# A change to a kernel

A Trainium2 kernel in raw Bass. Each change is traced through the code before it is run; then its result is given, and at the end why.

## The inputs

From the reference program:

~~~python
kernel_name = 'mk_xattn_ffn_d1_seqx_r4_7fadb3'
~~~

The reference program's inputs, by name, type and shape:

~~~text
x: float32 [4, 512, 512]
ctx_2048: float32 [4, 512, 512]
itok_BxS_0_1023: int32 [4, 512]
L0_xattn_W_kvc: float32 [512, 128]
L0_xattn_W_dq: float32 [512, 192]
L0_xattn_W_uq: float32 [192, 2048]
L0_xattn_W_qr: float32 [192, 1024]
L0_xattn_W_uk: float32 [128, 2048]
L0_xattn_W_kr: float32 [128, 64]
L0_xattn_W_uv: float32 [128, 2048]
L0_xattn_W_o: float32 [2048, 512]
L0_ffn_gate_w: float32 [2048, 512]
L0_ffn_gate_b: float32 [2048]
L0_ffn_val_w: float32 [2048, 512]
L0_ffn_val_b: float32 [2048]
L0_ffn_out_w: float32 [512, 2048]
L0_ffn_out_b: float32 [512]
~~~

## The kernel

This version passes the check below. Parts that the changes do not touch are left out, as marked.

~~~python
from contextlib import ExitStack
import numpy as np
import concourse.bass as bass
from concourse import mybir
ALU = mybir.AluOpType
ACT = mybir.ActivationFunctionType
AX = mybir.AxisListType
F32 = mybir.dt.float32
BF16 = mybir.dt.bfloat16
I32 = mybir.dt.int32
U32 = mybir.dt.uint32
P = 128
BATCH, LQ, LK, DM = 4, 512, 512, 512
H, HD, ROPE, KVC, QC = 16, 128, 64, 128, 192
HID = 2048
LOOKBACK = 8
NEG = -1e30
EPS = 1e-5
SCALE = float(1.0 / np.sqrt(HD + ROPE).astype(np.float32))
MAGIC = 12582912.0
TOK = BATCH * LQ
T = TOK // P
KD = DM // P
NG = 4
GH = H // NG
FC = 4
FK = HID // P
NM = 3
WCOL = DM * HID // P
WCH = 8
WC = WCOL // WCH
def wait(eng, sem, value):
    if not (isinstance(value, int) and value <= 0):
        eng.wait_ge(sem, value)
def build(nc, x, ctxT, itok, itokT, cs, cosn, sinn, wkvc, wdq, uqT, ukT, uvT, wo, qr, kr, gate, val, outw,
          gate_b, val_b, out_b, y):
    WMAX = LK // P
    ctx = ExitStack()
    with ctx:
        def sb(name, shape, dt=F32):
            return ctx.enter_context(nc.sbuf_tensor(name, shape, dt))
        def sem(name):
            return ctx.enter_context(nc.semaphore(name))
        bank = [ctx.enter_context(nc.psum_tensor(f"bank{n}", [P, 512], F32)) for n in range(8)]
# ... lines 45 to 78 left out
        seg_lo = {1: sb("seg_lo1", [P, T]), WMAX: sb("seg_lo4", [P, T])}
        asum = sb("asum", [P, NM, WCH])
        asum1 = sb("asum1", [P, NM])
        gam = sb("gam", [P, NM])
        thr = sb("thr", [P, NM])
        nthr = sb("nthr", [P, NM])
        xf = x_all[:, :, :].rearrange("p t n -> p (t n)")
        seg_r = xf[:, 0:2048].bitcast(I32)
# ... lines 87 to 89 left out
        lrow_i = xf[:, 6656:7168].bitcast(I32)
        tern = sb("tern", [P, NM, WCOL], BF16)
        ternf = tern[:, :, :].rearrange("p m c -> p (m c)").bitcast(F32)
        wo_sb = ternf[:, 0:8192].rearrange("p (h n) -> p h n", h=H)
# ... lines 94 to 97 left out
        tern_o = tern[:, 2, :].rearrange("p (k n) -> p k n", k=FK)
        stage = sb("stage", [P, NM, WC])
        uqT_sb = stage[:, :, :].rearrange("p m c -> p (m c)").rearrange("p (h n) -> p h n", h=H)
        vo = sb("vo", [P, H, DM])
# ... lines 102 to 128 left out
        def key_windows(W):
            KW, HU = W * P, GH // W
            kwin = win[:, 0:KW]
            krz = win[:, KW:3 * KW].rearrange("p (n k) -> p n k", n=2)
            kvwin = win[:, 3 * KW:4 * KW].rearrange("p (w n) -> p w n", w=W)
            wide = win[:, 2 * LK:4 * LK].rearrange("p (r j n) -> p r j n", r=2, j=GH)
            ol = [wide[:, n, :, :] if W == 1 else ol_few[:, n:n + 1, :] for n in range(2)]
            return kwin, krz, kvwin, ol
# ... lines 137 to 156 left out
        tmpb = sb("tmpb", [P, WC], BF16)
# ... lines 158 to 162 left out
        names = """const_ld seg_ld ctx_ld0 ctx_ld1 ctx_ld2 ctx_ld3 kvw_ld uw_ld vow_ld x0_ld x_ld qw_ld cs_ld st_ld bias_ld stored
# ... lines 164 to 167 left out
            win_ready bn_done aggr_done veps_done xn_ready exp_done pt_ready ql_ready kv_ready
            xnT_ready qc_ready p_ready qr_ready rstd_ready sums_done tern_lt tern_done
            asum_red gam_ps gam_ready gam_a gam_b
            bn2 aggr2 veps2 rstd2 xn2 gx2 gxc2 rx2 sx2 xr2 xq_ready dx2 sgv_ready xt2 xqT_ready gate_ps val_ps
            g_ready v_ready th_ready t_ready h_ready mh_part mh_done gh_done rh_done sh_done hr_done
            hq_ready tr_done hqT_ready o_done so_ready xb_ready y_ready""".split()
        S = {n: sem(n) for n in names}
        block = ctx.enter_context(nc.Block())
        @block.sync
        def _(sp):
# ... lines 178 to 191 left out
            def pieces(c):
                for m, w in enumerate((gate, val, outw)):
                    sp.dma_start(stage[:, m, :], w[bass.ds(c, 1)].rearrange("o p n -> (o p) n")).then_inc(S["st_ld"], 16)
            sp.wait_ge(S["uqk_ps"], NG)
            pieces(0)
            with sp.Fori(1, WCH) as i:
                sp.wait_ge(S["sums_done"], NM * i)
                pieces(i)
            sp.wait_ge(S["sums_done"], NM * WCH)
            pieces(0)
            with sp.Fori(WCH + 1, T - 1) as i:
                sp.wait_ge(S["tern_done"], NM * (i - WCH))
                pieces(i - WCH)
            sp.wait_ge(S["tern_done"], NM * (T - 1 - WCH))
            pieces(WCH - 1)
            sp.wait_ge(S["ql_done"], T * NG)
# ... lines 208 to 212 left out
        def _(pe):
# ... lines 214 to 255 left out
            def phase1(W):
                NU, HU, KW = NG * W, GH // W, W * P
                kwin, krz, kvwin, ol = key_windows(W)
                mask = mask4[:, 0:KW]
                def turn_x(i):
                    wait(pe, S["kv_ready"], i)
                    pe.wait_ge(S["xn_ready"], i + 1)
                    for k in range(KD):
                        mm = nc.tensor.transpose(ps_prep[:, k * P:(k + 1) * P], xn[:, k * P:(k + 1) * P], identf[:, :])
                    mm.then_inc(S["xt_done"], 1)
                def latent_q(i):
                    pe.wait_ge(S["xnT_ready"], i + 1)
                    pe.wait_ge(S["cs_ld"], (i + 1) * 16)
                    for j in range(2):
                        for k in range(KD):
                            nc.tensor.matmul(ps_prep[:, j * P:(j + 1) * P], wdq_sb[:, k, j * P:(j + 1) * P], xnT[:, k, :],
                                             start=(k == 0), stop=(k == KD - 1))
                    nc.tensor.transpose(ps_prep[:, 2 * P:3 * P], cs_sb[:, 0:P], identf[:, :])
                    nc.tensor.transpose(ps_prep[:, 3 * P:4 * P], cs_sb[:, P:2 * P], identf[:, :]).then_inc(S["qc_done"], 1)
                def turn_keys(i):
                    pe.wait_ge(S["qc_ready"], i + 1)
                    for w in range(W):
                        mm = nc.tensor.transpose(ps_prep[:, w * P:(w + 1) * P], kwin[:, w * P:(w + 1) * P], identf[:, :])
                    mm.then_inc(S["kt_done"], 1)
                def project(i, g):
                    G = i * NG + g
# ... lines 282 to 297 left out
                def scores(i, u):
                    U, g, s = i * NU + u, u // W, u % W
                    G = i * NG + g
# ... lines 301 to 315 left out
                def turn_probs(U, r):
                    pe.wait_ge(S["p_ready"], U + 1)
                    wait(pe, S["pt_ready"], U)
                    for k in range(4):
                        mm = nc.tensor.transpose(ps_pt[:, k * P:(k + 1) * P], pr[r][:, k * P:(k + 1) * P], identf[:, :])
                    mm.then_inc(S["pt_done"], 1)
                def mix(U, i):
                    pe.wait_ge(S["pt_ready"], U + 1)
                    pe.wait_ge(S["kv_ready"], i + 1)
                    wait(pe, S["ol_ready"], U)
                    for w in range(W):
                        mm = nc.tensor.matmul(ps_ol[:, 0:HU * P], kvwin[:, w, :],
                                              pt_sb[:, :].rearrange("p (j w n) -> p j w n", j=HU, w=W)[:, :, w, :],
                                              start=(w == 0), stop=(w == W - 1))
                    mm.then_inc(S["pv_done"], 1)
                def out_proj(U, i, u):
                    pe.wait_ge(S["ol_ready"], U + 1)
                    if u == 0:
                        wait(pe, S["out_added"], i)
                    for j in range(HU):
                        h = u * HU + j
                        mm = nc.tensor.matmul(ps_out[:, :], ol[u % 2][:, j, :], vo[:, h, :],
                                              start=(h == 0), stop=(h == H - 1))
                    mm.then_inc(S["op_done"], 1)
                def tile(i, first=False, last=False):
                    for u in range(NU):
                        U, g = i * NU + u, u // W
                        scores(i, u)
                        if not (first and u == 0):
                            turn_probs(U - 1, (u - 1) % 2)
                        if u == 0:
                            turn_keys(i)
                        if u % W == 0:
                            if g < NG - 1:
                                project(i, g + 1)
                            elif not last:
                                project(i + 1, 0)
                            if g == 1 and not last:
                                turn_x(i + 1)
                            if g == 2 and not last:
                                latent_q(i + 1)
                        if not (first and u == 0):
                            mix(U - 1, i if u else i - 1)
                        if not (first and u <= 1):
                            out_proj(U - 2, i if u > 1 else i - 1, (u - 2) % NU)
                pe.wait_ge(S["qw_ld"], 32)
                pe.wait_ge(S["uqk_ev"], 2 * NG)
                turn_x(0)
                latent_q(0)
                pe.wait_ge(S["vo_ev"], H)
                project(0, 0)
                tile(0, first=True)
                with pe.Fori(1, WCH) as i:
                    tile(i)
                pe.wait_ge(S["asum_red"], 1)
                pe.wait_ge(S["qc_ready"], WCH + 1)
                nc.tensor.matmul(ps_prep[:, 0:NM], ones[:, :], asum1[:, :], start=True, stop=True).then_inc(S["gam_ps"], 1)
                pe.wait_ge(S["gam_a"], 1)
                with pe.Fori(WCH, T - 1) as i:
                    tile(i)
                tile(T - 1, last=True)
                U = T * NU
                turn_probs(U - 1, (NU - 1) % 2)
                mix(U - 1, T - 1)
                out_proj(U - 2, T - 1, NU - 2)
                out_proj(U - 1, T - 1, NU - 1)
                pe.wait_ge(S["sub_done"], T * NU)
                pe.wait_ge(S["ol_ready"], T * NU)
                pe.wait_ge(S["out_added"], T)
            pe.wait_ge(S["flag_ready"], 1)
            spread = pe.value_load(flag_i[0:1, 0:1], min_val=0, max_val=4 * T)
            with pe.If(spread.eq(0)):
                phase1(1)
            with pe.Else():
                phase1(WMAX)
            def turn_xq(t):
                pe.wait_ge(S["xq_ready"], t + 1)
                wait(pe, S["xqT_ready"], t)
                for k in range(KD):
                    mm = nc.tensor.transpose(ps_xt[:, 0:256].bitcast(BF16)[:, k * P:(k + 1) * P], xq[:, k * P:(k + 1) * P], identb[:, :])
                mm.then_inc(S["xt2"], 1)
            def gate_val(t, c):
                C = t * FC + c
                if c == 0:
                    pe.wait_ge(S["xqT_ready"], t + 1)
                wait(pe, S["g_ready"], C - 1)
                for k in range(KD):
                    mm = nc.tensor.matmul(ps_g[c % 2][:, :], xqT[:, k, :], tern_g[:, k, c * 512:(c + 1) * 512],
                                          start=(k == 0), stop=(k == KD - 1))
                mm.then_inc(S["gate_ps"], 1)
                wait(pe, S["v_ready"], C - 1)
                for k in range(KD):
                    mm = nc.tensor.matmul(ps_v[c % 2][:, :], xqT[:, k, :], tern_v[:, k, c * 512:(c + 1) * 512],
                                          start=(k == 0), stop=(k == KD - 1))
                mm.then_inc(S["val_ps"], 1)
            def turn_h(t):
                pe.wait_ge(S["hq_ready"], t + 1)
                for j in range(4):
                    wait(pe, S["hqT_ready"], 4 * t + max(j - 1, 0))
                    for k in range(4):
                        mm = nc.tensor.transpose(ps_tr[j % 2][:, 0:256].bitcast(BF16)[:, k * P:(k + 1) * P],
                                                 hq[:, (4 * j + k) * P:(4 * j + k + 1) * P], identb[:, :])
                    mm.then_inc(S["tr_done"], 1)
            def down(t):
                wait(pe, S["y_ready"], t)
                for k in range(FK):
                    if k % 4 == 0:
                        pe.wait_ge(S["hqT_ready"], 4 * t + k // 4 + 1)
                    mm = nc.tensor.matmul(ps_o[:, :], hqT[:, k, :], tern_o[:, k, :], start=(k == 0), stop=(k == FK - 1))
                mm.then_inc(S["o_done"], 1)
            def ffn(t, first=False, last=False):
                gate_val(t, 0)
                gate_val(t, 1)
                if not first:
                    turn_h(t - 1)
                gate_val(t, 2)
                if not first:
                    down(t - 1)
                gate_val(t, 3)
                if not last:
                    turn_xq(t + 1)
            pe.wait_ge(S["tern_done"], NM * WCH)
            turn_xq(0)
            ffn(0, first=True)
            with pe.Fori(1, T - 1) as t:
                ffn(t)
            ffn(T - 1, last=True)
            turn_h(T - 1)
            down(T - 1)
        @block.scalar
        def _(act):
            for g in range(NG):
                act.wait_ge(S["uqk_ps"], g + 1)
                half = 64 * (g // 2)
                nc.scalar.copy(uqk1[:, g * GH:(g + 1) * GH, :], ps_qa[:, :].rearrange("p (h n) -> p h n", h=GH)).then_inc(S["uqk_ev"], 1)
                nc.scalar.copy(uqk2[half:half + 64, (g % 2) * GH:(g % 2 + 1) * GH, :],
                               ps_qb[half:half + 64, :].rearrange("p (h n) -> p h n", h=GH)).then_inc(S["uqk_ev"], 1)
            act.wait_ge(S["kv_ps"], BATCH)
            for h in range(H):
                act.wait_ge(S["vo_ps"], h + 1)
                nc.scalar.copy(vo[:, h, :], (ps_qa if h % 2 == 0 else ps_qb)[:, :]).then_inc(S["vo_ev"], 1)
            def phase1(W):
                NU, HU, KW = NG * W, GH // W, W * P
                kvwin = key_windows(W)[2]
                def xT_out(i):
                    act.wait_ge(S["xt_done"], i + 1)
                    wait(act, S["qc_done"], i)
                    nc.scalar.copy(xnT[:, :, :], ps_prep[:, :].rearrange("p (k n) -> p k n", k=KD)).then_inc(S["xnT_ready"], 1)
                def q_out(i):
                    act.wait_ge(S["qc_done"], i + 1)
                    wait(act, S["ql_done"], i * NG)
                    wait(act, S["qr_done"], i * NG)
                    wait(act, S["rope_ab"], i * NG)
                    nc.scalar.copy(qcs[:, 0, :], ps_prep[:, 0:P])
                    nc.scalar.copy(qcs[0:64, 1, :], ps_prep[0:64, P:2 * P])
                    nc.scalar.copy(qcs[64:P, 2, :], ps_prep[64:P, P:2 * P])
                    nc.scalar.copy(qcs[:, 3:5, :], ps_prep[:, 2 * P:4 * P].rearrange("p (k n) -> p k n", k=2)).then_inc(S["qc_ready"], 1)
                def keys_out(i):
                    act.wait_ge(S["kt_done"], i + 1)
                    wait(act, S["pv_done"], i * NU)
                    nc.scalar.copy(kvwin[:, :, :], ps_prep[:, 0:KW].rearrange("p (w n) -> p w n", w=W)).then_inc(S["kv_ready"], 1)
                def ql_out(i, g):
                    G = i * NG + g
                    act.wait_ge(S["ql_done"], G + 1)
                    wait(act, S["sc_done"], (G - 1) * W)
                    nc.scalar.copy(ql[g % 2][:, :, :], ps_qa[:, :].rearrange("p (h n) -> p h n", h=GH)).then_inc(S["ql_ready"], 1)
                def probsT_out(U):
                    act.wait_ge(S["pt_done"], U + 1)
                    wait(act, S["pv_done"], U)
                    nc.scalar.copy(pt_sb[:, :], ps_pt[:, :]).then_inc(S["pt_ready"], 1)
                def tile(i, first=False, last=False, sums=False):
                    for u in range(NU):
                        U, g = i * NU + u, u // W
                        if not (first and u == 0):
                            probsT_out(U - 1)
                        act.wait_ge(S["sub_done"], U + 1)
                        nc.scalar.activation(pr[u % 2], pr[u % 2], ACT.Exp, scale=SCALE).then_inc(S["exp_done"], 1)
                        if u % W == 0:
                            if g < NG - 1:
                                ql_out(i, g + 1)
                            elif not last:
                                ql_out(i + 1, 0)
                            if g == 1 and not last:
                                xT_out(i + 1)
                            if g == 2 and not last:
                                q_out(i + 1)
                            if g == 3 and sums:
                                act.wait_ge(S["st_ld"], (i + 1) * 16 * NM)
                                for m in range(NM):
                                    nc.scalar.activation(stage[:, m, :], stage[:, m, :], ACT.Abs,
                                                         accum_out=asum[:, m, bass.ds(i, 1)]).then_inc(S["sums_done"], 1)
                        if u == 0:
                            keys_out(i)
                act.wait_ge(S["zeros"], 1)
                xT_out(0)
                q_out(0)
                ql_out(0, 0)
                tile(0, first=True, sums=True)
                with act.Fori(1, WCH) as i:
                    tile(i, sums=True)
                with act.Fori(WCH, T - 1) as i:
                    tile(i)
                tile(T - 1, last=True)
                probsT_out(T * NU - 1)
            act.wait_ge(S["flag_ready"], 1)
            spread = act.value_load(flag_i[0:1, 0:1], min_val=0, max_val=4 * T)
            with act.If(spread.eq(0)):
                phase1(1)
            with act.Else():
                phase1(WMAX)
            def xqT_out(t):
                act.wait_ge(S["xt2"], t + 1)
                wait(act, S["val_ps"], t * FC)
                nc.scalar.copy(xqT, ps_xt[:, 0:256].bitcast(BF16).rearrange("p (k n) -> p k n", k=KD)).then_inc(S["xqT_ready"], 1)
            def tanh(t, c):
                C = t * FC + c
                act.wait_ge(S["g_ready"], C + 1)
                wait(act, S["h_ready"], C - 1)
                nc.scalar.activation(th_sb[c % 2], g_sb[c % 2], ACT.Tanh, scale=0.5).then_inc(S["th_ready"], 1)
            def hT_out(t):
                for j in range(4):
                    act.wait_ge(S["tr_done"], 4 * t + j + 1)
                    wait(act, S["o_done"], t)
                    nc.scalar.copy(hqT[:, 4 * j:4 * j + 4, :],
                                   ps_tr[j % 2][:, 0:256].bitcast(BF16).rearrange("p (k n) -> p k n", k=4)).then_inc(S["hqT_ready"], 1)
            def hq_out(t):
                act.wait_ge(S["hr_done"], t + 1)
                wait(act, S["tr_done"], 4 * t)
                nc.scalar.activation(hq, h_sb, ACT.Copy, bias=-MAGIC).then_inc(S["hq_ready"], 1)
            def ffn(t, first=False, last=False):
                tanh(t, 0)
                tanh(t, 1)
                if not first:
                    hT_out(t - 1)
                tanh(t, 2)
                tanh(t, 3)
                if not last:
                    xqT_out(t + 1)
                hq_out(t)
            xqT_out(0)
            ffn(0, first=True)
            with act.Fori(1, T - 1) as t:
                ffn(t)
            ffn(T - 1, last=True)
            hT_out(T - 1)
        @block.gpsimd
        def _(pool):
            nc.gpsimd.memset(identf[:, :], 0.0).then_inc(S["pool_const"], 1)
            nc.gpsimd.memset(sel[:, :, :], 0.0).then_inc(S["pool_const"], 1)
            nc.gpsimd.iota(gpos_i[:, :], pattern=[[P, T]], base=0, channel_multiplier=1)
            nc.gpsimd.iota(lpos_i[:, :], pattern=[[0, BATCH], [P, 4]], base=0, channel_multiplier=1)
            nc.gpsimd.iota(bpos_i[:, :], pattern=[[LQ, BATCH], [0, 4]], base=0, channel_multiplier=0)
            nc.gpsimd.iota(lrow_i, pattern=[[1, LQ]], base=0, channel_multiplier=0)
            nc.gpsimd.iota(iota_i, pattern=[[1, LK]], base=0, channel_multiplier=0).then_inc(S["pool_const"], 1)
            pool.wait_ge(S["pool_const"], 3)
            nc.gpsimd.affine_select(out=identf[:, :], in_=identf[:, :], compare_op=ALU.not_equal, fill=1.0, base=0,
                                    pattern=[[-1, P]], channel_multiplier=1).then_inc(S["pool_const"], 1)
            for n in range(2):
                nc.gpsimd.affine_select(out=sel[:, n, :], in_=sel[:, n, :], compare_op=ALU.not_equal, fill=1.0,
                                        base=-n * (P - 1), pattern=[[0, P]], channel_multiplier=1).then_inc(S["pool_const"], 1)
            nc.gpsimd.memset(ones[:, :], 1.0)
            nc.gpsimd.memset(mhalf[:, :], -0.5)
            nc.gpsimd.memset(win[:, :], 0.0)
            nc.gpsimd.memset(qcs[:, :, :], 0.0).then_inc(S["zeros"], 1)
            def gather_x(t):
                nc.gpsimd.indirect_dma_start(x_all[:, t, :], None, x, bass.IndirectOffsetOnAxis(ap=idx[:, t:t + 1].bitcast(U32), axis=0)) \
                    .then_inc(S["x_ld" if t else "x0_ld"], 16)
            def gather_cs(i):
                wait(pool, S["qc_done"], i)
                nc.gpsimd.tensor_copy(idx_cs[:, :], idx_b[:, bass.ds(i, 1)]).then_inc(S["cs_idx"], 1)
                pool.wait_ge(S["cs_idx"], i + 1)
                nc.gpsimd.tensor_tensor(carry_p[:, :], mhalf[:, :], mhalf[:, :], ALU.add)
                nc.gpsimd.indirect_dma_start(cs_sb[:, :], None, cs, bass.IndirectOffsetOnAxis(ap=idx_cs[:, :].bitcast(U32), axis=0)) \
                    .then_inc(S["cs_ld"], 16)
            pool.wait_ge(S["idx_ready"], 1)
            gather_x(0)
            gather_cs(0)
            for t in range(1, T):
                gather_x(t)
            def inv_std(i, veps, done):
                pool.wait_ge(veps, i + 1)
                nc.gpsimd.tensor_tensor(rstd[:, :], ve[:, :], mhalf[:, :], ALU.pow).then_inc(done, 1)
            def phase1(W):
                NU, HU, KW = NG * W, GH // W, W * P
                rc = [r[:, 0:HU] for r in rc4]
                def rope_add(i, g):
                    G = i * NG + g
                    pool.wait_ge(S["rope_ab"], G + 1)
                    wait(pool, S["sc_done"], (G - 1) * W)
                    nc.gpsimd.tensor_tensor(qrt[g % 2][:, :, :], tA[:, :, :], tB[:, :, :], ALU.add).then_inc(S["qr_ready"], 1)
                def tile(i, last=False):
                    for u in range(NU):
                        U, g = i * NU + u, u // W
                        pool.wait_ge(S["rec_done"], U + 1)
                        p3 = pr[u % 2].rearrange("p (j n) -> p j n", j=HU)
                        nc.gpsimd.tensor_tensor(p3, p3, rc[u % 2][:, :].unsqueeze(2).to_broadcast([P, HU, KW]),
                                                ALU.mult).then_inc(S["p_ready"], 1)
                        if u % W == 0:
                            if g < NG - 1:
                                rope_add(i, g + 1)
                            elif not last:
                                rope_add(i + 1, 0)
                        if u == 0 and not last:
                            inv_std(i + 1, S["veps_done"], S["rstd_ready"])
                            gather_cs(i + 1)
                inv_std(0, S["veps_done"], S["rstd_ready"])
                rope_add(0, 0)
                with pool.Fori(0, T - 1) as i:
                    tile(i)
                tile(T - 1, last=True)
            pool.wait_ge(S["flag_ready"], 1)
            spread = pool.value_load(flag_i[0:1, 0:1], min_val=0, max_val=4 * T)
            with pool.If(spread.eq(0)):
                phase1(1)
            with pool.Else():
                phase1(WMAX)
            def hidden(t, c):
                C = t * FC + c
                pool.wait_ge(S["t_ready"], C + 1)
                pool.wait_ge(S["v_ready"], C + 1)
                wait(pool, S["hq_ready"], t)
                nc.gpsimd.tensor_tensor(h_sb[:, c * 512:(c + 1) * 512], th_sb[c % 2], v_sb[c % 2], ALU.mult).then_inc(S["h_ready"], 1)
            def x_bias(t):
                xt = x_all[:, bass.ds(t, 1), :].rearrange("p o n -> p (o n)")
                nc.gpsimd.tensor_tensor(xt, xt, ob_sb, ALU.add).then_inc(S["xb_ready"], 1)
            def scatter_y(t):
                pool.wait_ge(S["y_ready"], t + 1)
                wait(pool, S["stored"], t * 16)
                nc.gpsimd.tensor_copy(idx_y[:, :], idx[:, bass.ds(t, 1)]).then_inc(S["y_idx"], 1)
                pool.wait_ge(S["y_idx"], t + 1)
                nc.gpsimd.tensor_tensor(carry_p[:, :], mhalf[:, :], mhalf[:, :], ALU.add)
                nc.gpsimd.indirect_dma_start(y, bass.IndirectOffsetOnAxis(ap=idx_y[:, :].bitcast(U32), axis=0),
                                             y_sb, None).then_inc(S["stored"], 16)
            def ffn(t, first=False, last=False):
                for c in range(FC):
                    if c == 2:
                        if not last:
                            inv_std(t + 1, S["veps2"], S["rstd2"])
                        pool.wait_ge(S["xn2"], t + 1)
                        x_bias(t)
                    hidden(t, c)
                if not first:
                    scatter_y(t - 1)
            inv_std(0, S["veps2"], S["rstd2"])
            pool.wait_ge(S["bias_ld"], 48)
            ffn(0, first=True)
            with pool.Fori(1, T - 1) as t:
                ffn(t)
            ffn(T - 1, last=True)
            scatter_y(T - 1)
            pool.wait_ge(S["stored"], 16 * T)
        @block.vector
        def _(dve):
            dve.wait_ge(S["pool_const"], 4)
            nc.vector.tensor_copy(iota[:, :], iota_i)
            nc.vector.tensor_copy(identb[:, :], identf[:, :])
            nc.vector.tensor_copy(bpos[:, :], bpos_i[:, :])
            nc.vector.tensor_copy(val_c[:, :, 0], gpos_i[:, :])
            dve.wait_ge(S["seg_ld"], 32)
            step = [0]
            def stepped(ins):
                ins.then_inc(S["sort_step"], 1)
                step[0] += 1
                dve.wait_ge(S["sort_step"], step[0])
            stepped(nc.vector.tensor_scalar(val_c[:, :, 1], seg_i[:, :], -1.0, float(LK + LOOKBACK), ALU.max, ALU.min))
            stepped(nc.vector.scalar_tensor_tensor(out=key_c[:, :], in0=val_c[:, :, 1], scalar=float(LQ), in1=lpos_i[:, :],
                                                   op0=ALU.mult, op1=ALU.add))
            stepped(nc.vector.tensor_scalar(key_r, seg_r, -1.0, float(LK + LOOKBACK), ALU.max, ALU.min))
            stepped(nc.vector.scalar_tensor_tensor(out=key_r.rearrange("p (b n) -> p b n", b=BATCH),
                                                   in0=key_r.rearrange("p (b n) -> p b n", b=BATCH), scalar=float(LQ),
                                                   in1=lrow_i.unsqueeze(1).to_broadcast([P, BATCH, LQ]),
                                                   op0=ALU.mult, op1=ALU.add))
            dve.wait_ge(S["const_ld"], 32)
            for b in range(BATCH):
                kb = slice(b * LK, (b + 1) * LK)
                for q in range(4):
                    t = 4 * b + q
                    stepped(nc.vector.tensor_scalar(sort_junk, key_r[:, b * LQ:(b + 1) * LQ], key_c[:, t:t + 1], None,
                                                    ALU.is_lt, ALU.add, accum_out=rank[:, t:t + 1]))
                wait(dve, S["perm_ps"], b)
                for q in range(4):
# ... lines 697 to 719 left out
            stepped(nc.vector.tensor_tensor(bad[:, 3, :], bad[:, 3, :], base[:, :], ALU.subtract))
            stepped(nc.vector.tensor_scalar(bad[:, 2, :], bad[:, 3, :], float(P - 1), None, ALU.is_gt))
            stepped(nc.vector.tensor_reduce(flag[:, :], bad[:, 0:3, :], AX.XY, ALU.add))
            nc.vector.tensor_tensor(off_i[:, :], base[:, :], bpos[:, :], ALU.add)
            stepped(nc.vector.tensor_tensor(seg_hi[1][:, :], seg_s[:, :], base[:, :], ALU.subtract))
            nc.vector.tensor_scalar(seg_lo[1][:, :], seg_hi[1][:, :], -float(LOOKBACK), None, ALU.add)
            nc.vector.tensor_scalar(seg_lo[WMAX][:, :], seg_s[:, :], -float(LOOKBACK), None, ALU.add)
            stepped(nc.vector.tensor_copy(flag_i[:, :], flag[:, :]))
            nc.vector.memset(carry[:, :], 0.0).then_inc(S["flag_ready"], 1)
            def stats(i, bn, aggr, veps):
                nc.vector.bn_stats(st6[:, :], x_all[:, bass.ds(i, 1), :].rearrange("p o n -> p (o n)")).then_inc(bn, 1)
                dve.wait_ge(bn, i + 1)
                nc.vector.memset(carry[:, :], 0.0)
                nc.vector.bn_aggr(mv[:, :], st6[:, :]).then_inc(aggr, 1)
                dve.wait_ge(aggr, i + 1)
                nc.vector.tensor_scalar(ve[:, :], mv[:, 1:2], EPS, None, ALU.add).then_inc(veps, 1)
            def norm(i, rs, done):
                dve.wait_ge(rs, i + 1)
                nc.vector.tensor_scalar(xn[:, :], x_all[:, bass.ds(i, 1), :].rearrange("p o n -> p (o n)"),
                                        mv[:, 0:1], rstd[:, :], ALU.subtract, ALU.mult).then_inc(done, 1)
            def phase1(W):
                NU, HU, KW = NG * W, GH // W, W * P
                kwin, krz, _, ol = key_windows(W)
                mask, maskt = mask4[:, 0:KW], maskt4[:, 0:KW]
                mx, sm, rc = ([r[:, 0:HU] for r in rs] for rs in (mx4, sm4, rc4))
                def windows(i):
                    wait(dve, S["sc_done"], i * NU)
                    wait(dve, S["kt_done"], i)
                    if W == 1:
                        off = dve.value_load(off_i[0:1, bass.ds(i, 1)], min_val=0, max_val=TOK - P)
                    else:
                        off = (i // 4) * LK
                    nc.vector.tensor_copy(kwin[:, :], kv_cT[:, bass.ds(off, KW)]).then_inc(S["win_copied"], 1)
                    nc.vector.tensor_copy(krz[0:64, 0, :], kropeT[0:64, bass.ds(off, KW)]).then_inc(S["win_copied"], 1)
                    nc.vector.tensor_copy(krz[64:P, 1, :], kropeT[64:P, bass.ds(off, KW)]).then_inc(S["win_copied"], 1)
                    nc.vector.tensor_scalar(mask[:, :], iota[:, 0:KW], seg_hi[W][:, bass.ds(i, 1)], NEG, ALU.is_gt, ALU.mult).then_inc(S["mask_parts"], 1)
                    nc.vector.tensor_scalar(maskt[:, :], iota[:, 0:KW], seg_lo[W][:, bass.ds(i, 1)], NEG, ALU.is_lt, ALU.mult).then_inc(S["mask_parts"], 1)
                    dve.wait_ge(S["mask_parts"], 2 * i + 2)
                    dve.wait_ge(S["win_copied"], 3 * i + 3)
                    nc.vector.tensor_tensor(mask[:, :], mask[:, :], maskt[:, :], ALU.add).then_inc(S["win_ready"], 1)
                def rope_mul(i, g):
                    G = i * NG + g
                    n = GH // 2
                    dve.wait_ge(S["qr_done"], G + 1)
                    dve.wait_ge(S["qc_ready"], i + 1)
                    wait(dve, S["qr_ready"], G)
                    nc.vector.tensor_tensor(tA[:, :, :], ps_qb[:, 0:n * P].rearrange("p (j n) -> p j n", j=n),
                                            qcs[:, 3, :].unsqueeze(1).to_broadcast([P, n, P]), ALU.mult)
                    nc.vector.tensor_tensor(tB[:, :, :], ps_qb[:, n * P:2 * n * P].rearrange("p (j n) -> p j n", j=n),
                                            qcs[:, 4, :].unsqueeze(1).to_broadcast([P, n, P]), ALU.mult).then_inc(S["rope_ab"], 1)
                def latent_out(U, r):
                    dve.wait_ge(S["pv_done"], U + 1)
                    wait(dve, S["op_done"], U - 1)
                    nc.vector.tensor_copy(ol[r][:, :, :], ps_ol[:, 0:HU * P].rearrange("p (j n) -> p j n", j=HU)).then_inc(S["ol_ready"], 1)
                def add_out(i):
                    dve.wait_ge(S["op_done"], (i + 1) * NU)
                    xt = x_all[:, bass.ds(i, 1), :].rearrange("p o n -> p (o n)")
                    nc.vector.tensor_tensor(xt, ps_out[:, :], xt, ALU.add).then_inc(S["out_added"], 1)
                def ternary(i):
                    c = i - WCH
                    dve.wait_ge(S["st_ld"], (i + 1) * 16 * NM)
                    for m in range(NM):
                        if m:
                            dve.wait_ge(S["tern_done"], c * NM + m)
                        nc.vector.tensor_scalar(tmpb[:, :], stage[:, m, :], nthr[:, m:m + 1], None, ALU.is_lt).then_inc(S["tern_lt"], 1)
                        dve.wait_ge(S["tern_lt"], c * NM + m + 1)
                        nc.vector.scalar_tensor_tensor(out=tern[:, m, bass.ds(c * WC, WC)], in0=stage[:, m, :], scalar=thr[:, m:m + 1],
                                                       in1=tmpb[:, :], op0=ALU.is_gt, op1=ALU.subtract).then_inc(S["tern_done"], 1)
                def tile(i, first=False, last=False, terns=False):
                    for u in range(NU):
                        U, g = i * NU + u, u // W
                        if u == 0:
                            windows(i)
                        sc3 = ps_s[u % 2][:, :].rearrange("p (j n) -> p j n", j=HU)
                        p3 = pr[u % 2].rearrange("p (j n) -> p j n", j=HU)
                        dve.wait_ge(S["sc_done"], U + 1)
                        nc.vector.tensor_reduce(mx[u % 2][:, :], sc3, AX.X, ALU.max).then_inc(S["max_done"], 1)
                        dve.wait_ge(S["max_done"], U + 1)
                        wait(dve, S["pt_done"], U - 1)
                        nc.vector.tensor_tensor(p3, sc3, mx[u % 2][:, :].unsqueeze(2).to_broadcast([P, HU, KW]),
                                                ALU.subtract).then_inc(S["sub_done"], 1)
                        dve.wait_ge(S["exp_done"], U + 1)
                        nc.vector.tensor_reduce(sm[u % 2][:, :], p3, AX.X, ALU.add).then_inc(S["sum_done"], 1)
                        dve.wait_ge(S["sum_done"], U + 1)
                        nc.vector.reciprocal(rc[u % 2][:, :], sm[u % 2][:, :]).then_inc(S["rec_done"], 1)
                        if u % W == 0:
                            if g < NG - 1:
                                rope_mul(i, g + 1)
                            elif not last:
                                rope_mul(i + 1, 0)
                        if not (first and u == 0):
                            latent_out(U - 1, (u - 1) % 2)
                        if u == 1 and not first:
                            add_out(i - 1)
                        if u == 0 and first:
                            dve.wait_ge(S["x_ld"], 16 * (T - 1))
                        if u == 0 and not last:
                            wait(dve, S["xt_done"], i + 1)
                            stats(i + 1, S["bn_done"], S["aggr_done"], S["veps_done"])
                            norm(i + 1, S["rstd_ready"], S["xn_ready"])
                        if u == 3 * W and terns:
                            ternary(i)
                dve.wait_ge(S["x0_ld"], 16)
                stats(0, S["bn_done"], S["aggr_done"], S["veps_done"])
                norm(0, S["rstd_ready"], S["xn_ready"])
                rope_mul(0, 0)
                dve.wait_ge(S["zeros"], 1)
                tile(0, first=True)
                with dve.Fori(1, WCH) as i:
                    tile(i)
                dve.wait_ge(S["sums_done"], NM * WCH)
                nc.vector.tensor_reduce(asum1[:, :], asum[:, :, :], AX.X, ALU.add).then_inc(S["asum_red"], 1)
                dve.wait_ge(S["gam_ps"], 1)
                nc.vector.tensor_scalar(gam[:, :], ps_prep[:, 0:NM], 1.0 / (DM * HID), 1e-5, ALU.mult, ALU.max).then_inc(S["gam_a"], 1)
                dve.wait_ge(S["gam_a"], 1)
                nc.vector.tensor_scalar(thr[:, :], gam[:, :], 0.5, None, ALU.mult).then_inc(S["gam_b"], 1)
                nc.vector.tensor_scalar(nthr[:, :], gam[:, :], -0.5, None, ALU.mult).then_inc(S["gam_b"], 1)
                dve.wait_ge(S["gam_b"], 2)
                dve.wait_ge(S["vo_ps"], H)
                with dve.Fori(WCH, T - 1) as i:
                    tile(i, terns=True)
                tile(T - 1, last=True, terns=True)
                latent_out(T * NU - 1, (NU - 1) % 2)
                add_out(T - 1)
            dve.wait_ge(S["flag_ready"], 1)
            spread = dve.value_load(flag_i[0:1, 0:1], min_val=0, max_val=4 * T)
            with dve.If(spread.eq(0)):
                phase1(1)
            with dve.Else():
                phase1(WMAX)
            def quant_x(t):
                dve.wait_ge(S["out_added"], T) if isinstance(t, int) and t == 0 else None
                stats(t, S["bn2"], S["aggr2"], S["veps2"])
                norm(t, S["rstd2"], S["xn2"])
                dve.wait_ge(S["xn2"], t + 1)
                nc.vector.tensor_reduce(gx[:, :], xn[:, :], AX.X, ALU.max, apply_absolute_value=True).then_inc(S["gx2"], 1)
                dve.wait_ge(S["gx2"], t + 1)
                nc.vector.tensor_scalar(gxc[:, :], gx[:, :], 1e-5, None, ALU.max).then_inc(S["gxc2"], 1)
                dve.wait_ge(S["gxc2"], t + 1)
                nc.vector.reciprocal(rx[:, :], gxc[:, :]).then_inc(S["rx2"], 1)
                nc.vector.tensor_scalar(dx[:, :], gxc[:, :], 1.0 / 127.0, None, ALU.mult).then_inc(S["dx2"], 1)
                dve.wait_ge(S["rx2"], t + 1)
                nc.vector.tensor_scalar(sx[:, :], rx[:, :], 127.0, None, ALU.mult).then_inc(S["sx2"], 1)
                dve.wait_ge(S["sx2"], t + 1)
                nc.vector.tensor_scalar(xn[:, :], xn[:, :], sx[:, :], MAGIC, ALU.mult, ALU.add).then_inc(S["xr2"], 1)
                dve.wait_ge(S["xr2"], t + 1)
                wait(dve, S["xt2"], t)
                nc.vector.tensor_scalar(xq, xn[:, :], -MAGIC, None, ALU.add).then_inc(S["xq_ready"], 1)
            def scale_x(t):
                dve.wait_ge(S["dx2"], t + 1)
                nc.vector.tensor_scalar(sgv[:, :], gam[:, 0:2], dx[:, :], None, ALU.mult).then_inc(S["sgv_ready"], 1)
                dve.wait_ge(S["sgv_ready"], t + 1)
            def max_h(t, c):
                dve.wait_ge(S["h_ready"], t * FC + c + 1)
                nc.vector.tensor_reduce(mh4[:, c:c + 1], h_sb[:, c * 512:(c + 1) * 512], AX.X, ALU.max,
                                        apply_absolute_value=True).then_inc(S["mh_part"], 1)
            def chunk(t, c):
                C = t * FC + c
                dve.wait_ge(S["gate_ps"], C + 1)
                wait(dve, S["t_ready"], C - 1)
                nc.vector.scalar_tensor_tensor(out=g_sb[c % 2], in0=ps_g[c % 2][:, :], scalar=sgv[:, 0:1],
                                               in1=gb_sb[:, c * 512:(c + 1) * 512], op0=ALU.mult, op1=ALU.add).then_inc(S["g_ready"], 1)
                dve.wait_ge(S["val_ps"], C + 1)
                wait(dve, S["h_ready"], C - 1)
                nc.vector.scalar_tensor_tensor(out=v_sb[c % 2], in0=ps_v[c % 2][:, :], scalar=sgv[:, 1:2],
                                               in1=vb_sb[:, c * 512:(c + 1) * 512], op0=ALU.mult, op1=ALU.add).then_inc(S["v_ready"], 1)
                if c:
                    max_h(t, c - 1)
                dve.wait_ge(S["th_ready"], C + 1)
                nc.vector.scalar_tensor_tensor(out=th_sb[c % 2], in0=th_sb[c % 2], scalar=1.0, in1=g_sb[c % 2],
                                               op0=ALU.add, op1=ALU.mult).then_inc(S["t_ready"], 1)
            def quant_h(t):
                dve.wait_ge(S["mh_part"], (t + 1) * FC)
                nc.vector.tensor_reduce(mh[:, :], mh4[:, :], AX.X, ALU.max).then_inc(S["mh_done"], 1)
                dve.wait_ge(S["mh_done"], t + 1)
                nc.vector.tensor_scalar(gh[:, :], mh[:, :], 0.5, 1e-5, ALU.mult, ALU.max).then_inc(S["gh_done"], 1)
                dve.wait_ge(S["gh_done"], t + 1)
                nc.vector.reciprocal(rh[:, :], gh[:, :]).then_inc(S["rh_done"], 1)
                dve.wait_ge(S["rh_done"], t + 1)
                nc.vector.tensor_scalar(sh[:, :], rh[:, :], 63.5, None, ALU.mult).then_inc(S["sh_done"], 1)
                dve.wait_ge(S["sh_done"], t + 1)
                nc.vector.tensor_scalar(h_sb, h_sb, sh[:, :], MAGIC, ALU.mult, ALU.add).then_inc(S["hr_done"], 1)
            def finish(t):
                dve.wait_ge(S["o_done"], t + 1)
                dve.wait_ge(S["xb_ready"], t + 1)
                dve.wait_ge(S["so_ready"], t + 1)
                xt = x_all[:, bass.ds(t, 1), :].rearrange("p o n -> p (o n)")
                wait(dve, S["stored"], t * 16)
                nc.vector.scalar_tensor_tensor(out=y_sb, in0=ps_o[:, :], scalar=so[:, :], in1=xt,
                                               op0=ALU.mult, op1=ALU.add).then_inc(S["y_ready"], 1)
            def scale_o(t):
                nc.vector.tensor_scalar(so[:, :], gh[:, :], 1.0 / 127.0, gam[:, 2:3], ALU.mult, ALU.mult).then_inc(S["so_ready"], 1)
            def ffn(t, first=False, last=False):
                scale_x(t)
                chunk(t, 0)
# ... lines 915 to 926 left out
            ffn(0, first=True)
            with dve.Fori(1, T - 1) as t:
                ffn(t)
            ffn(T - 1, last=True)
            finish(T - 1)
def kernel(x, ctx_2048, itok_BxS_0_1023, L0_xattn_W_kvc, L0_xattn_W_dq, L0_xattn_W_uq, L0_xattn_W_qr,
# ... lines 933 to 944 left out
    def swap(w):
        return np.concatenate([w.reshape(w.shape[0], -1, 2, half)[:, :, 1:2], w.reshape(w.shape[0], -1, 2, half)[:, :, 0:1]],
                              axis=2).reshape(w.shape)
# ... lines 948 to 969 left out
    args = [nc.dram_tensor(f"in_{n}", v.shape, mybir.dt.from_np(v.dtype), kind="ExternalInput").ap() for n, v in arrays.items()]
    args.append(nc.dram_tensor("y", (TOK, DM), F32, kind="ExternalOutput").ap())
# ... lines 972 to 975 left out
~~~

## The check

Each version is built for the chip and then run in the instruction-level simulator with its race detector on. The run must end, and the outputs must be finite and agree with the reference within bounds. A version can fail by a data race, a semaphore race, a deadlock, NaN or inf, wrong values, a read of memory that it has not written, or a refusal by the build. The simulator fills memory that was never written with NaN and refuses most reads of bytes that still belong to an earlier tile.

## Change 1, to the kernel above

~~~diff
--- before.py
+++ after.py
@@ -384,7 +384,7 @@
                 pe.wait_ge(S["out_added"], T)
             pe.wait_ge(S["flag_ready"], 1)
             spread = pe.value_load(flag_i[0:1, 0:1], min_val=0, max_val=4 * T)
-            with pe.If(spread.eq(0)):
+            with pe.If(spread < 1):
                 phase1(1)
             with pe.Else():
                 phase1(WMAX)
@@ -519,7 +519,7 @@
                 probsT_out(T * NU - 1)
             act.wait_ge(S["flag_ready"], 1)
             spread = act.value_load(flag_i[0:1, 0:1], min_val=0, max_val=4 * T)
-            with act.If(spread.eq(0)):
+            with act.If(spread < 1):
                 phase1(1)
             with act.Else():
                 phase1(WMAX)
@@ -625,7 +625,7 @@
                 tile(T - 1, last=True)
             pool.wait_ge(S["flag_ready"], 1)
             spread = pool.value_load(flag_i[0:1, 0:1], min_val=0, max_val=4 * T)
-            with pool.If(spread.eq(0)):
+            with pool.If(spread < 1):
                 phase1(1)
             with pool.Else():
                 phase1(WMAX)
@@ -785,6 +785,7 @@
                         dve.wait_ge(S["tern_lt"], c * NM + m + 1)
                         nc.vector.scalar_tensor_tensor(out=tern[:, m, bass.ds(c * WC, WC)], in0=stage[:, m, :], scalar=thr[:, m:m + 1],
                                                        in1=tmpb[:, :], op0=ALU.is_gt, op1=ALU.subtract).then_inc(S["tern_done"], 1)
+                    dve.wait_ge(S["tern_done"], (c + 1) * NM)
                 def tile(i, first=False, last=False, terns=False):
                     for u in range(NU):
                         U, g = i * NU + u, u // W
@@ -843,7 +844,7 @@
                 add_out(T - 1)
             dve.wait_ge(S["flag_ready"], 1)
             spread = dve.value_load(flag_i[0:1, 0:1], min_val=0, max_val=4 * T)
-            with dve.If(spread.eq(0)):
+            with dve.If(spread < 1):
                 phase1(1)
             with dve.Else():
                 phase1(WMAX)
~~~

### Trace

1. The diff, hunk by hunk.
- PE: `pe.If(spread.eq(0))` becomes `pe.If(spread < 1)`; touches `spread`, loaded from `flag_i[0:1, 0:1]`, and the choice of `phase1(1)` or `phase1(WMAX)`.
- ACT: the same, on `act.If`.
- POOL: the same, on `pool.If`.
- DVE `ternary`: adds `dve.wait_ge(S["tern_done"], (c + 1) * NM)` after the loop over `m`; touches semaphore `tern_done` only.
- DVE: the same condition change, on `dve.If`.
No buffer, bank or shape is added.

2. Range of `spread`. It is written by `stepped(nc.vector.tensor_copy(flag_i[:, :], flag[:, :]))`, from `tensor_reduce(flag[:, :], bad[:, 0:3, :], AX.XY, ALU.add)`. `bad[:, 2, :]` comes from `is_gt`, so it holds 0 or 1. The writers of `bad[:, 0:2, :]` are left out. Each load declares `min_val=0, max_val=4 * T`; T = 2048 / 128 = 16, so 0..64. Three rows of 16 give at most 48 if all are indicators, which fits under 64.

3. Do the two conditions, read as arithmetic, differ on some value? At 0: `eq(0)` true, `< 1` true. At 1: both false. At 48 and 64: both false. They part only on a negative value, which `min_val=0` excludes. On 0..64 a signed and an unsigned compare give the same answer.

4. Can the engines take different arms? PE, ACT, POOL and DVE carry the same new condition. Each load follows `wait_ge(S["flag_ready"], 1)`; the increment sits on the `memset(carry...)` issued after `stepped` has waited for the `flag_i` copy to complete. All four read one finished value. The printed SP lines hold no branch, and their counts (`sums_done`, `tern_done`, `ql_done` at `T * NG`) have no factor W.

5. Is `spread < 1` a legal operand for `If`? `spread` is a loaded value, so `<` on it yields an expression of the same kind as `.eq(0)`; equality needs a method because of Python's `==`, ordering does not. Could the declared range fold the comparison to a constant? The range 0..64 holds values on both sides of 1, so neither constant follows from it. How the builder lowers `<` under an engine's `If` is not printed, and the Trainium skill does not say; no printed line shows an illegal operand.

6. Who increments `tern_done`? Only `scalar_tensor_tensor(out=tern[:, m, ...]).then_inc(S["tern_done"], 1)` on DVE, once per `m`, NM = 3 per call. `ternary(i)` is called at `u == 3 * W and terns`: u = 3 of NU = 4 for W = 1, u = 12 of NU = 16 for W = 4, once per tile. Tiles with `terns=True` are `Fori(WCH, T - 1)`, i = 8..14, and `tile(T - 1, ...)`, i = 15.

7. Can the new wait exceed what has been issued?
- i = 8: c = 0, increments 1..3, wait for 3.
- i = 9: c = 1, increments 4..6, wait for 6.
- i = 12: c = 4, increments 13..15, wait for 15.
- i = 14: c = 6, wait for 21.
- i = 15: c = 7, Python integer, increments 22..24, wait for 24 = `NM * WCH`, the value in PE's `wait_ge(S["tern_done"], NM * WCH)`.
Every target equals the count DVE itself has issued just above the wait.

8. Do those three instructions depend on anything after the wait? They need `st_ld` at `(i + 1) * 16 * NM`, `tern_lt` and earlier `tern_done` values, all waited for above. For i = 8 that is 432: nine calls of `pieces` at 48 each, the ninth after `sums_done` reaches 24. For i = 9, SP waits `tern_done >= 3` and loads `pieces(1)`, giving 480. For i = 15, SP waits 21 and loads `pieces(7)`, giving 768. These waits stood before the change; the new wait names no other engine's increment, so it closes no cycle.

9. Can different increments meet the new wait? One engine increments, and the next increment, number `(c + 1) * 3 + 1`, is issued only in the following tile, behind this wait. The value reached is exactly the three of this call plus all earlier ones. The expression `(c + 1) * NM` with `c = i - WCH` has the same arithmetic as the existing `c * NM + m + 1`, and is positive on every trip.

10. Neighbours on DVE. Before: the m = 2 write of `tern`, which reads `tmpb` and `stage[:, 2, :]`. After, W = 1: the tile ends, and `windows(i + 1)` follows; W = 4: unit 13's `wait_ge(S["sc_done"], U + 1)`. On the last tile `latent_out` or unit 13 follows. The wait removes no ordering. It adds one: what DVE issues next, `windows(i + 1)` at W = 1, now comes after the completed m = 2 read.

11. Weighing. No wait is removed, and as arithmetic the two conditions agree over 0..64 on all four engines. The added wait is met by DVE's own increments at 3, 6, ... 24. The riskiest new item is the `spread < 1` condition on the value read from `flag_i`, closed by `min_val=0` on each `value_load` and by `wait_ge(S["flag_ready"], 1)`; a small residual risk lies in its lowering. The version should pass.

Verdict before the run: it passes the check (chance of passing: 90 in 100).

### Result

The version passed the check.

## Why change 1 passed

A near version failed with a data race:

~~~text
RaceCondition: Single-core race (core 0)
WRITE(tmpb) without proper synchronization with prior op READ(tmpb) which is DVE instruction #448, but this WRITE is only synchronized with DVE instructions through #447.
[cut]
~~~

From that version to this one:

~~~diff
--- before.py
+++ after.py
@@ -786,4 +786,5 @@
                         nc.vector.scalar_tensor_tensor(out=tern[:, m, bass.ds(c * WC, WC)], in0=stage[:, m, :], scalar=thr[:, m:m + 1],
                                                        in1=tmpb[:, :], op0=ALU.is_gt, op1=ALU.subtract).then_inc(S["tern_done"], 1)
+                    dve.wait_ge(S["tern_done"], (c + 1) * NM)
                 def tile(i, first=False, last=False, terns=False):
                     for u in range(NU):
~~~

The most delicate place is the reuse of `tmpb` after `ternary`: in a left-out line `maskt4` is `tmpb[:, 0:LK]`, and `windows(i + 1)` writes it as `maskt`. Each `m` writes it with `tensor_scalar(tmpb[:, :], ..., ALU.is_lt)` and reads it as `in1=tmpb[:, :]`. For m = 1 and 2, `if m: dve.wait_ge(S["tern_done"], c * NM + m)` puts the write after the previous read. For m = 0 there is no such wait.

The added `dve.wait_ge(S["tern_done"], (c + 1) * NM)` puts the write of `maskt` in `windows(i + 1)`, which at W = 1 follows with no self-wait before it, after the m = 2 read. It waits for 3, 6, ... 24, counts DVE has already issued, so it cannot hang.

The near version lacks this line. Its message says WRITE(tmpb) is synchronized only through DVE #447 while READ(tmpb) is #448. Likely #447 is the m = 2 `is_lt` write (awaited through `tern_lt`), #448 the m = 2 read, and the write that of `maskt` in the next tile's `windows`. The rule comes from the message: on DVE, a write of bytes that an earlier instruction reads needs a wait or an explicit drain between them.

The original kernel passes without the line. It likely ran `phase1(WMAX)`, where unit 13's `max_done` wait stands between the m = 2 read and the next `windows`; at W = 1 no self-wait does. Taken together, the two diffs show that the near version is the kernel above with only the four `spread < 1` conditions changed, so that change brought the report on. Why `spread.eq(0)` did not take `phase1(1)` is not printed.

The Trainium skill (PSUM — Partial Sum Buffer) calls the VectorE queue strict FIFO; its measured same-engine hazard elsewhere is read-after-write. Harm on a chip is unclear.

The trace in hindsight. Step 10 decided it: at W = 1 the new wait puts `windows(i + 1)`, whose `maskt` is a slice of `tmpb`, after the completed m = 2 read. The trace gave this as a side benefit; the near version's race shows that this order is required once the condition is `spread < 1`. Step 11 rightly ranked that condition as riskiest, but it closed the item with `min_val=0` and `flag_ready`, which the near version also has; the line that makes the version pass is the new wait.

The counts hold: 432, 480 and 768 on `st_ld`; 3, 6, 15, 21 and 24 on `tern_done`.

Step 2's bound of 48 rested on left-out writers of `bad[:, 0:2, :]`. Step 5 guessed that `<` yields a usable expression; the pass settles that `spread < 1` builds and runs. The near version, set beside the kernel above, shows that this form also changes what the checker reports, which the trace did not foresee; the mechanism is not printed.

To carry over. When a change touches the branch around a loop and adds a same-engine wait, list each scratch buffer reused across trips and find the wait that orders the last read of one trip before the first write of the next. A guard such as `if m:` leaves a call's first write without a direct wait, and a view such as `maskt4` may write the buffer earlier still.
